# A change to a kernel

A Trainium2 kernel in raw Bass. Each change is traced through the code before it is run; then its result is given, and at the end why.

## The inputs

From the reference program:

~~~python
kernel_name = 'mk_gnn_preln_d2_gnn_r8_2edf58'
~~~

The reference program's inputs, by name, type and shape:

~~~text
x: float32 [12500, 32]
src: int32 [400000]
dst: int32 [400000]
edge_attr_3: float32 [400000, 3]
edge_weight: float32 [400000]
L0_gnn_Wq: float32 [32, 32]
L0_gnn_Wk: float32 [32, 32]
L0_gnn_Wv: float32 [32, 32]
L0_gnn_Wo: float32 [32, 32]
L1_gnn_w1: float32 [1, 64]
L1_gnn_b1: float32 [64]
L1_gnn_w2: float32 [64, 384]
L1_gnn_b2: float32 [384]
~~~

## The kernel

This version passes the check below. Parts that the changes do not touch are left out, as marked.

~~~python
from contextlib import ExitStack
from math import pi, sqrt
import concourse.bass as bass
from concourse import mybir
FP32 = mybir.dt.float32
BF16 = mybir.dt.bfloat16
FP16 = mybir.dt.float16
I32 = mybir.dt.int32
U32 = mybir.dt.uint32
ALU = mybir.AluOpType
ACT = mybir.ActivationFunctionType
AX = mybir.AxisListType
P = 128
NODES, EDGES, D = 12500, 400000, 32
HEADS, DH = 4, 8
BLOCKS = 98
NODES_PAD = P * BLOCKS
GROUP = 4
# ... lines 19 to 21 left out
T = 54
SLOTS = 3132
CHUNKS = SLOTS // T
PAIRS = CHUNKS // 2
EDGES_PAD = P * SLOTS
TRI = 3
SIX = 2 * TRI
PACKS = 3
PACK = T // PACKS
HALF = PACK // 2 * P
PIECE = T * P // 4
TOP = float(1 << 14)
# ... lines 34 to 45 stand in the diff
HC = DH + 1
SUMS = HEADS * HC
HID = 64
VU = 8
JC = 16
COLS = 32
FOLDS = (3, 2, 3) * PACKS
# ... lines 53 to 62 left out
def spread_front(ap, n):
    return ap.rearrange("p (o a) -> p o a", o=1).to_broadcast([ap.shape[0], n, ap.shape[1]])
def chain(engine, done, base=0):
    count = [0]
    def settle():
        engine.wait_ge(done, base + count[0])
    def step(instruction, hold=True):
        count[0] += 1
        instruction.then_inc(done, 1)
        if hold:
            settle()
    step.count, step.settle = count, settle
    return step
def own_block(engine):
    engine.addr_align(alignment=256, offset=0, max_nops=0)
# ... lines 78 to 90 left out
def build_identity(pool, step, ident):
    step(pool.memset(ident[:, :], 0.0))
    step(pool.affine_select(out=ident[:, :], in_=ident[:, :], compare_op=ALU.not_equal, fill=1.0,
                            base=0, pattern=[[-1, P]], channel_multiplier=1))
# ... lines 95 to 104 left out
    step(nc.vector.scalar_tensor_tensor(out=h, in0=h, scalar=0.0, in1=spread(var[:, :], D),
                                        op0=ALU.max, op1=ALU.mult))
def prologue(nc, a, k):
    with ExitStack() as ctx:
        sb = lambda name, shape, dt=FP32: ctx.enter_context(nc.sbuf_tensor(name, shape, dt))
        pb = lambda name, shape, dt=FP32: ctx.enter_context(nc.psum_tensor(name, shape, dt))
        sem = lambda name: ctx.enter_context(nc.semaphore(name))
# ... lines 112 to 114 left out
        zeros = sb("zeros", [P, SLOTS])
# ... lines 116 to 147 left out
        q_filled = sem("q_filled")
        pool_done, vec_done, act_done = sem("pool_done"), sem("vec_done"), sem("act_done")
        consts_ready, root_asked, root_done = sem("consts_ready"), sem("root_asked"), sem("root_done")
        staged, turned, hT_ready, projected, q_out, kv_out = (sem(n) for n in (
            "staged", "turned", "hT_ready", "projected", "q_out", "kv_out"))
        onehots, counted, rows_asked, ends_loaded = (sem(n) for n in ("onehots", "counted", "rows_asked", "ends_loaded"))
        rows_here = [sem(f"rows_here{i}") for i in range(PARTS)]
        first_asked, q_spread, tables, ptr_out, table_asked = (sem(n) for n in (
            "first_asked", "q_spread", "tables", "ptr_out", "table_asked"))
        own_here, qfirst_here, lns = sem("own_here"), sem("qfirst_here"), sem("lns")
        hT_free = sem("hT_free")
        with nc.Block(no_gpsimd_drain=True) as block:
            @block.sync
            def _(sp):
# ... lines 162 to 166 left out
                        sp.dma_start(wqkv[j * D:(j + 1) * D, j, n * D:(n + 1) * D], a[w]).then_inc(w_loaded, 16)
                dst = a["dst"].rearrange("(p s) -> p s", s=SLOTS)
                with nc.allow_non_contiguous_dma(reason="one word per partition"):
# ... lines 170 to 175 stand in the diff
                sp.dma_start(a["q"].rearrange("(p b) c -> p b c", b=BLOCKS), q[:, 0:BLOCKS, :]).then_inc(tables, 16)
                sp.wait_ge(table_asked, 1)
                sp.dma_start(a["ptr"].rearrange("(p b) c -> p b c", b=BLOCKS), pair[:, :, :]).then_inc(ptr_out, 16)
# ... lines 179 to 181 left out
            def _(pool):
                step = chain(pool, pool_done)
                nc.gpsimd.iota(starts_i[:, :], pattern=[[BLOCKS, P + 1]], base=0, channel_multiplier=0).then_inc(consts_ready, 1)
                nc.gpsimd.iota(lows_i[:, :], pattern=[[1, BB]], base=0, channel_multiplier=0).then_inc(consts_ready, 1)
                nc.gpsimd.iota(nid_i[:, :], pattern=[[1, BB]], base=0, channel_multiplier=BLOCKS).then_inc(consts_ready, 1)
                nc.gpsimd.iota(edge_i[:, :], pattern=[[0, 1]], base=0, channel_multiplier=SLOTS).then_inc(consts_ready, 1)
# ... lines 188 to 197 left out
                pool.wait_ge(q_filled, 16 * D)
                pool.wait_ge(q_out, TURNS)
                for b in range(BLOCKS):
                    if b == BLOCKS - 10:
# ... lines 202 to 205 left out
                        nc.gpsimd.indirect_dma_start(own[:, :], None, a["ptr"], mine_at).then_inc(own_here, 16)
                        nc.gpsimd.indirect_dma_start(k["q_first"][:, :], None, a["q"], mine_at).then_inc(qfirst_here, 16)
                    if (b + 1) % PART == 0 or b == 0:
                        pool.wait_ge(first_asked, (b + 1) // PART + 1)
                    nc.gpsimd.indirect_dma_start(
                        a["qexp"], bass.IndirectOffsetOnAxis(ap=first_i[:, b:b + 1].bitcast(U32), axis=0),
                        q[:, b, :], None, bounds_check=EDGES_PAD - 1, oob_is_err=False).then_inc(q_spread, 16)
                pool.wait_ge(q_spread, 16 * BLOCKS)
                pool.wait_ge(qfirst_here, 16)
            @block.scalar
            def _(act):
# ... lines 217 to 223 stand in the diff
                with act.Fori(0, TURNS) as i:
                    act.wait_ge(turned, i + 1)
                    nc.scalar.activation(hT[:, :, :].rearrange("p g n -> p (g n)"),
                                         psT[:, :, :].rearrange("p a n -> p (a n)")[:, 0:BATCH * P],
                                         ACT.Copy).then_inc(hT_ready, 1)
                    act.wait_ge(projected, i + 1)
                    nc.scalar.activation(
                        q[:, bass.ds(i * (BATCH * GROUP), BATCH * GROUP), :].rearrange("p (g j) c -> p g j c", j=GROUP),
                        psM[:, :, 0:GROUP * 3 * D].rearrange("p g (j c) -> p g j c", j=GROUP)[:, :, :, 0:D],
                        ACT.Copy, scale=1.0 / sqrt(DH)).then_inc(q_out, 1)
            @block.tensor
            def _(pe):
                pe.wait_ge(onehots, 1)
                for s in range(SC_):
                    nc.tensor.matmul(psC[:, 0:BB], above[:, s, 0:P], ones[:, :], start=(s == 0), stop=False)
                    last = nc.tensor.matmul(psC[:, 0:BB], here[:, s, :], less[:, s, :], start=False, stop=(s == SC_ - 1))
                last.then_inc(counted, 1)
                pe.wait_ge(w_loaded, 16 * GROUP * 3)
                pe.wait_ge(pool_done, 4)
                with pe.Fori(0, TURNS) as i:
                    pe.wait_ge(staged, i + 1)
                    for g in range(BATCH):
                        last = nc.tensor.transpose(psT[:, (g * P) // 512, (g * P) % 512:(g * P) % 512 + P],
# ... lines 247 to 249 left out
                    for g in range(BATCH):
                        last = nc.tensor.matmul(psM[:, g, 0:GROUP * 3 * D], hT[:, g, :],
# ... lines 252 to 254 left out
            def _(vec):
# ... lines 256 to 288 left out
                for g in range(PARTS):
# ... lines 290 to 295 left out
                    lo, hi, at = ptr[:, part_lo:part_hi], ptr[:, part_lo + 1:part_hi + 1], slice(part_lo, part_hi)
# ... lines 297 to 301 left out
                lo, hi = ptr[:, 0:BLOCKS], ptr[:, 1:BB]
# ... lines 303 to 322 left out
def attention(nc, a, k):
    with ExitStack() as ctx:
        sb = lambda name, shape, dt=FP32: ctx.enter_context(nc.sbuf_tensor(name, shape, dt))
        sem = lambda name: ctx.enter_context(nc.semaphore(name))
        T1 = T + 1
        src_i = [sb(f"src_i{b}", [P, T], I32) for b in range(2)]
# ... lines 329 to 332 left out
        same = sb("same", [P, T1])
# ... lines 334 to 336 left out
        psQ, psD = (ctx.enter_context(nc.psum_tensor(n, [P, 2048], FP32)) for n in ("psQ", "psD"))
# ... lines 338 to 348 left out
        frame = [sb(f"frame_out{b}", [P, T, 9]) for b in range(2)]
        sgn, inv, xy = sb("sgn", [P, T]), sb("inv", [P, T]), sb("xy", [P, T])
        zrow = sb("zrow", [2, STATE])
        w1, b1, scale = sb("w1", [P, 1]), sb("b1", [P, 1]), sb("scale", [P, 1])
# ... lines 353 to 357 left out
        src_loaded, dst_loaded, attr_loaded, q_loaded, kv_here, stored = (
            [sem(f"{n}{b}") for b in range(2)] for n in ("src_loaded", "dst_loaded", "attr_loaded", "q_loaded", "kv_here", "stored"))
        kv_free, dst_free, attr_free, q_free = (sem(n) for n in ("kv_free", "dst_free", "attr_free", "q_free"))
        flags_ready, spread_ready, q_scanned, exps_asked, exps_ready = (sem(n) for n in (
            "flags_ready", "spread_ready", "q_scanned", "exps_asked", "exps_ready"))
        sums_ready, sums_copied, rn_asked, rn_ready = (sem(n) for n in ("sums_ready", "sums_copied", "rn_asked", "rn_ready"))
        frame_ready, frame_free = sem("frame_ready"), sem("frame_free")
# ... lines 365 to 368 left out
        vec_done, zrow_set, chunk_begun = sem("vec_done2"), sem("zrow_set"), sem("chunk_begun")
        edges = lambda name: a[name].rearrange("(p s) -> p s", s=SLOTS)
        with nc.Block(no_gpsimd_drain=True) as block:
            @block.sync
            def _(sp):
                base = a["dst_ext"]
                before = base[0:EDGES_PAD].rearrange("(p s) -> p s", s=SLOTS)
# ... lines 376 to 436 left out
            def _(pe):
                pe.wait_ge(scale_steps, 1)
                for j in range(3):
                    turn = nc.tensor.matmul(psD[0:1, j * P:(j + 1) * P], tops[:, j:j + 1], k["ident"][:, :], start=True, stop=True)
# ... lines 441 to 487 left out
            def _(vec):
# ... lines 489 to 522 left out
                with vec.Fori(0, PAIRS) as i:
                    step = chain(vec, vec_done, base + i * (2 * steps))
                    for b in range(2):
# ... lines 526 to 536 left out
                        step(v.tensor_copy(k["same"][:, bass.ds(i * 2 + b, 1), :].rearrange("p c t -> p (c t)"), same[:, :]))
# ... lines 538 to 561 left out
                        flat = lambda x: x[:, :, :].rearrange("p c t -> p (c t)")
# ... lines 563 to 589 left out
def node_attention(nc, a, k):
    with ExitStack() as ctx:
        sb = lambda name, shape, dt=FP32: ctx.enter_context(nc.sbuf_tensor(name, shape, dt))
        pb = lambda name, shape, dt=FP32: ctx.enter_context(nc.psum_tensor(name, shape, dt))
        sem = lambda name: ctx.enter_context(nc.semaphore(name))
        per_turn = BATCH * GROUP
        blocks_of = lambda i: min(per_turn, BLOCKS - i * per_turn)
        tail = sb("tail", [P, 3, SUMS])
        rows = sb("rows", [SUMS, 3, P])
# ... lines 599 to 615 left out
        wo_loaded, tail_ready, turned, rows_ready, ex_asked, ex_done, carry_ready, carry_back = (sem(n) for n in (
# ... lines 617 to 621 left out
        vec_done, pool_done = sem("vec_done3"), sem("pool_done3")
        with nc.Block(no_gpsimd_drain=True) as block:
# ... lines 624 to 663 left out
            def _(pe):
                pe.wait_ge(tail_ready, 1)
                for n in range(3):
                    last = nc.tensor.transpose(psA[0:SUMS, n, :], tail[:, n, :], ident[:, :])
# ... lines 668 to 672 left out
                for i in range(TURNS):
                    pe.wait_ge(staged, i + 1)
                    for g in range(BATCH):
                        last = nc.tensor.transpose(psT[:, g // 4, (g % 4) * P:(g % 4 + 1) * P], stage[:, g, :], ident[:, :])
                    last.then_inc(stage_turned, 1)
                    pe.wait_ge(hT_ready, i + 1)
                    for g in range(BATCH):
                        last = nc.tensor.matmul(psM[:, g // 4, (g % 4) * P:(g % 4 + 1) * P], hT[:, g, :],
# ... lines 681 to 683 left out
            def _(vec):
# ... lines 685 to 720 left out
                for i in range(TURNS):
# ... lines 722 to 737 left out
                    step(v.tensor_copy(turned_hs[:, at, 0:VU], hs[:, at, 0:VU]))
                    step(v.tensor_copy(turned_hs[:, at, VU:D].rearrange("p b (i u) -> p b u i", i=3),
                                       hs[:, at, VU:D].rearrange("p b (u i) -> p b u i", i=3)))
                    vec.sem_inc(h_ready, 1)
def tensor_product(nc, a, k):
    with ExitStack() as ctx:
# ... lines 744 to 750 stand in the diff
        whigh, wlow = sb("whigh", [P, 384], FP16), sb("wlow", [P, 384], FP16)
# ... lines 752 to 777 stand in the diff
            "radial_ready", "prod_done", "prod_ready", "sum_ready", "sum_free"))
        ops_copied, turned_ready, turned_copied, ops_free, flags_ready, red_free, scanned, run_copied = (sem(n) for n in (
            "ops_copied", "turned_ready", "turned_copied", "ops_free", "flags_ready4", "red_free", "scanned", "run_copied"))
        seeded, vec_done, chunk_begun = sem("seeded"), sem("vec_done4"), sem("chunk_begun4")
        with nc.Block(no_gpsimd_drain=True) as block:
            @block.sync
            def _(sp):
                sources = a["src"].rearrange("(p s) -> p s", s=SLOTS)
                frames = a["frame"].rearrange("(p s) c -> p (s c)", s=SLOTS)
                def load_src(b, at):
                    sp.dma_start(src_i[b][:, :], sources[:, bass.ds(at, T)]).then_inc(src_loaded[b], 16)
                def load_frame(b, at):
                    sp.dma_start(frame[b][:, :, :].rearrange("p t c -> p (t c)"), frames[:, bass.ds(at * 9, 9 * T)]).then_inc(frame_here[b], 16)
                def stack_up(r, pack, chunk, h, first=False):
                    if not first:
                        sp.wait_ge(radial_ready, (pack - 1) * GPP)
                    cols = slice(h * 2 * HALF, (h + 1) * 2 * HALF)
                    sp.dma_start(stack[:, r, :], a["hid"][bass.ds(chunk * P, P), cols]).then_inc(stacked[r], 16)
                    sp.dma_start(capped[0:HID, r, :], a["hid"][bass.ds(chunk * P, HID), cols]).then_inc(stacked[r], 16)
# ... lines 797 to 800 left out
                sp.dma_start(raw[0:HID, 1, :], a["w2"]).then_inc(w_loaded, 16)
                sp.dma_start(raw[HID:P, 1, :], a["b2"].to_broadcast([HID, 384])).then_inc(w_loaded, 16)
# ... lines 803 to 806 left out
                def body(i, last):
                    for b in range(2):
                        c1 = i * 2 + b + 1
                        if not (last and b == 1):
                            for h in range(PACKS):
                                pack = (b + 1) * PACKS + h
                                stack_up(pack % 2, i * (2 * PACKS) + pack, i * 2 + (b + 1), h)
                        if not last:
                            sp.wait_ge(frame_free, c1)
# ... lines 816 to 818 left out
            def _(pool):
                own_block(pool)
# ... lines 821 to 832 stand in the diff
                    pack, slot = g // GPP, g // GPP % 2
                    if g % GPP == 0:
                        pe.wait_ge(stacked[slot], (i + pack // 2) * 32 + 32)
                    pe.wait_ge(prod_done, 3 * (i * (2 * GPP) + g) + 3)
                    for t in range(TRI):
                        at = ((g % GPP) * TRI + t) * P
                        nc.tensor.matmul(psR[:, g % 2, t, 0:384], stack[:, slot, at:at + P], whigh[:, :], start=True, stop=False)
                        last_mm = nc.tensor.matmul(psR[:, g % 2, t, 0:384], capped[:, slot, at:at + P], wlow[:, :], start=False, stop=True)
                    last_mm.then_inc(radial_ready, 1)
                def sums(i, s):
                    r, q = s % 2, i * (2 * SPP) + s
                    pe.wait_ge(sum_free, q + 2)
                    pe.wait_ge(prod_done, q * 6 + 12)
# ... lines 846 to 851 left out
                    last_mm.then_inc(sum_ready, 1)
                pe.wait_ge(scales_steps, 1)
                nc.tensor.matmul(psS[0:1, 0:P], tops[:, :], ident[:, :], start=True, stop=True).then_inc(scales_back, 1)
                pe.wait_ge(scales_steps, 2)
                nc.tensor.matmul(psS[:, 0:3], ones_row[:, :], scales0[:, 1:4], start=True, stop=True).then_inc(scales_back, 1)
# ... lines 857 to 868 left out
            @block.scalar
            def _(act):
# ... lines 871 to 947 stand in the diff
                step(v.memset(zrow[:, :], 0.0))
# ... lines 949 to 955 stand in the diff
                    block_of = lambda lo, n: raw[:, x, lo:lo + n].rearrange("p (u v) -> p u v", u=VU)
                    r11 = raw[:, x, 192:384].rearrange("p (u v f) -> p u v f", u=VU, f=3)
                    to = new[:, x, 0:256].rearrange("p (j u) -> p u j", j=JC)
                    to_xy = new[:, x, 256:384].rearrange("p (j u) -> p u j", j=JC)
                    along, across = to[:, VU:2 * VU, VU:JC], to_xy[:, :, VU:JC]
                    for out_, frm, coef in (
                            (to[:, 0:VU, 0:VU], block_of(0, 64), N0 * C0),
# ... lines 963 to 990 left out
                step(v.tensor_tensor(wlow[0:HID, :], new[0:HID, 0, :], whigh[0:HID, :], ALU.subtract))
                bias, piece = new[HID:P, 1, :], new[HID:P, 0, :]
                step(v.tensor_scalar(bias, bias, scales[HID:P, 3:4], None, ALU.mult))
                step(v.memset(piece, 0.0))
                for j in range(3):
                    step(v.tensor_copy(wlow[HID:P, :], bias))
                    step(v.scalar_tensor_tensor(out=piece, in0=wlow[HID:P, :], scalar=ident[HID:P, HID + j:HID + j + 1], in1=piece, op0=ALU.mult, op1=ALU.add))
# ... lines 998 to 1097 stand in the diff
        pb = lambda name, shape, dt=FP32: ctx.enter_context(nc.psum_tensor(name, shape, dt))
        sem = lambda name: ctx.enter_context(nc.semaphore(name))
        per_turn = BATCH * GROUP
        blocks_of = lambda i: min(per_turn, BLOCKS - i * per_turn)
        tail, rows = sb("tail5", [P, 2, D]), sb("rows5", [D, 2, P])
# ... lines 1103 to 1106 left out
        tail_ready, turned, carry_ready, carry_back, patch_here, patch_ready, patched, x_ready, x_stored, vec_done = (
            sem(n) for n in ("tail_ready5", "turned5", "carry_ready5", "carry_back5", "patch_here5", "patch_ready5",
                             "patched5", "x_ready", "x_stored", "vec_done5"))
        sums_here = [sem(f"sums_here{i}") for i in range(TURNS)]
        with nc.Block(no_gpsimd_drain=True) as block:
# ... lines 1112 to 1120 left out
            def _(pool):
                nc.gpsimd.indirect_dma_start(patch[:, :], None, a["state2"], bass.IndirectOffsetOnAxis(
                    ap=k["end_i"][:, :].bitcast(U32), axis=0)).then_inc(patch_here, 16)
                pool.wait_ge(patch_ready, 1)
                nc.gpsimd.indirect_dma_start(a["state2"], bass.IndirectOffsetOnAxis(
                    ap=k["patch_i"][:, :].bitcast(U32), axis=0), patch[:, :], None,
                    bounds_check=EDGES_PAD - 1, oob_is_err=False).then_inc(patched, 16)
                pool.wait_ge(patched, 16)
                for b in range(BLOCKS):
                    nc.gpsimd.indirect_dma_start(state[:, b, :], None, a["state2"], bass.IndirectOffsetOnAxis(
                        ap=k["last_i"][:, b:b + 1].bitcast(U32), axis=0)).then_inc(sums_here[b // per_turn], 16)
            @block.tensor
            def _(pe):
                pe.wait_ge(tail_ready, 1)
                nc.tensor.transpose(psA[0:D, 0, :], tail[:, 0, :], k["ident"][:, :])
                nc.tensor.transpose(psA[0:D, 1, :], tail[:, 1, :], k["ident"][:, :]).then_inc(turned, 1)
                pe.wait_ge(carry_ready, 1)
                nc.tensor.transpose(psB[:, :], totals[:, 0:P], k["ident"][0:D, 0:D]).then_inc(carry_back, 1)
            @block.vector
# ... lines 1140 to 1146 stand in the diff
                step(v.tensor_copy(rows[:, :, :], psA[0:D, :, :]))
                step(v.memset(totals[:, 0:1], 0.0))
                step(v.tensor_tensor_scan(totals[:, 1:P + 1], rows[:, 1, :], rows[:, 0, :], 0.0, ALU.mult, ALU.add))
# ... lines 1150 to 1163 left out
def gnn_kernel(nc, a):
    with ExitStack() as ctx:
        sb = lambda name, shape, dt=FP32: ctx.enter_context(nc.sbuf_tensor(name, shape, dt))
# ... lines 1167 to 1176 left out
        k["same"] = sb("same_all", [P, CHUNKS, T + 1])
        k["tops0"] = sb("tops0", [1, 8])
        with ExitStack() as states:
            k["peak"] = states.enter_context(nc.sbuf_tensor("peak", [P, HEADS, T + 1], FP32))
# ... lines 1181 to 1187 stand in the diff
           L1_gnn_w1, L1_gnn_b1, L1_gnn_w2, L1_gnn_b2):
    import numpy as np
    import concourse.bacc as bacc
    from concourse.bass_utils import run_bass_kernel_spmd
    def padded(array, rows, value=0):
        array = np.asarray(array)
        fill = np.full((rows - array.shape[0],) + array.shape[1:], value, array.dtype)
# ... lines 1195 to 1220 left out
~~~

## The check

Each version is built for the chip and then run in the instruction-level simulator with its race detector on. The run must end, and the outputs must be finite and agree with the reference within bounds. A version can fail by a data race, a semaphore race, a deadlock, NaN or inf, wrong values, a read of memory that it has not written, or a refusal by the build. The simulator fills memory that was never written with NaN and refuses most reads of bytes that still belong to an earlier tile.

## Change 1, to the kernel above

~~~diff
--- before.py
+++ after.py
@@ -34,12 +34,15 @@
 GPC = T // TRI
 GPP = GPC // PACKS
 TWO_PACKS = CHUNKS * PACKS // 2
+TURN = 2 * PACKS
+SCANS = 4
 SPC = T // SIX
 SPP = SPC // PACKS
 ROWW = 128
 SP_, SC_ = 116, 27
 BB = BLOCKS + 1
 PARTS = 9
+FILLS = 11
 PART = BB // PARTS
 STATE = 40
 WEIGHT_AT = 1792
@@ -170,6 +173,9 @@
                     sp.dma_start(mine_i[:, :], dst[:, 0:1]).then_inc(ends_loaded, 16)
                     sp.dma_start(last_dst[:, :], dst[:, SLOTS - 1:SLOTS]).then_inc(ends_loaded, 16)
                     sp.dma_start(prev_dst[:, :], a["dst_ext"][0:EDGES_PAD].rearrange("(p s) -> p s", s=SLOTS)[:, 0:1]).then_inc(ends_loaded, 16)
+                rows = a["qexp"][0:EDGES_PAD, :].rearrange("(p s) c -> p (s c)", s=SLOTS)
+                for j in range(FILLS, D):
+                    sp.dma_start(rows[:, j * SLOTS:(j + 1) * SLOTS], zeros[:, :]).then_inc(q_filled, 16)
                 sp.wait_ge(q_out, TURNS)
                 sp.wait_ge(kv_out, TURNS)
                 sp.dma_start(a["kv"].rearrange("(p b) c -> p b c", b=BLOCKS), kv[:, 0:BLOCKS, :]).then_inc(tables, 16)
@@ -217,7 +223,7 @@
                 step = chain(act, act_done)
                 act.wait_ge(pool_done, 1)
                 rows = a["qexp"][0:EDGES_PAD, :].rearrange("(p s) c -> p (s c)", s=SLOTS)
-                for j in range(D):
+                for j in range(FILLS):
                     act.dma_start(rows[:, j * SLOTS:(j + 1) * SLOTS], zeros[:, :]).then_inc(q_filled, 16)
                 act.wait_ge(root_asked, 1)
                 nc.scalar.activation(var[:, :], var[:, :], ACT.Sqrt).then_inc(root_done, 1)
@@ -744,7 +750,7 @@
         sb = lambda name, shape, dt=FP32: ctx.enter_context(nc.sbuf_tensor(name, shape, dt))
         pb = lambda name, shape, dt=FP32: ctx.enter_context(nc.psum_tensor(name, shape, dt))
         sem = lambda name: ctx.enter_context(nc.semaphore(name))
-        T1 = T + 1
+        P1 = PACK + 1
         GC = SIX * COLS
         stack = sb("stack", [P, 2, 2 * HALF], FP16)
         capped = sb("capped", [P, 2, 2 * HALF], FP16)
@@ -752,26 +758,26 @@
         tops, tops0, scales0, scales = sb("tops4", [P, 1]), k["tops0"], sb("scales0", [1, 4]), sb("scales", [P, 4])
         ones_row = sb("ones_row4", [1, P])
         src_i = [sb(f"src4_{b}", [P, T], I32) for b in range(2)]
-        feat = [sb(f"feat{b}", [P, T, D]) for b in range(2)]
+        feat = [sb(f"feat{h}", [P, PACK, D]) for h in range(PACKS)]
         frame = [sb(f"frame{b}", [P, T, 9]) for b in range(2)]
-        ops = [sb(f"ops{b}", [P, T, 3 * JC]) for b in range(2)]
-        parts = sb("parts", [P, T, 3, 3 * VU])
+        ops = [sb(f"ops{b}", [P, PACK, 3 * JC]) for b in range(2)]
+        parts, back = sb("parts", [P, PACK, 3, 3 * VU]), sb("back", [P, PACK, 3, 3 * VU])
         prod = [sb(f"prod{r}", [P, SIX, JC, COLS]) for r in range(2)]
-        red = [sb(f"red{b}", [P, T, COLS]) for b in range(2)]
-        seed, run = sb("seed", [P, D, T1]), k["run"]
-        out = sb("out4", [P, T, D])
-        raw, new = (out[:, :, :].rearrange("p t c -> p (t c)")[:, n * 768:(n + 1) * 768].rearrange("p (x c) -> p x c", x=2) for n in range(2))
+        red = [sb(f"red{b}", [P, PACK, COLS]) for b in range(2)]
+        seed, run = sb("seed", [P, D, P1]), k["run"]
+        out = sb("out4", [P, PACK, D])
+        raw, new = sb("raw4", [P, 2, 384]), sb("new4", [P, 2, 384])
         zrow = sb("zrow4", [1, D])
         ident = k["ident"]
         psR = pb("psR", [P, 2, TRI, 512])
         psS = pb("psS", [P, 512])
         psF = pb("psF", [P, 512])
-        same_c = psF[:, 0:VU * T1].rearrange("p (c t) -> p c t", t=T1)
-        axes = psF[:, 0:9 * T].rearrange("p (t n i) -> p t n i", n=3, i=3)
+        axes = [psF[:, b * 9 * PACK:(b + 1) * 9 * PACK] for b in range(2)]
+        same_c = psF[:, 18 * PACK:18 * PACK + VU * P1].rearrange("p (c t) -> p c t", t=P1)
         w_loaded, zrow_set, rows_set = sem("w_loaded4"), sem("zrow_set4"), sem("rows_set")
         scales_steps, scales_back = sem("scales_steps"), sem("scales_back")
-        src_loaded, feat_here, frame_here, stacked = ([sem(f"{n}{b}") for b in range(2)] for n in (
-            "src_loaded4", "feat_here", "frame_here", "stacked"))
+        src_loaded, frame_here, stacked = ([sem(f"{n}{b}") for b in range(2)] for n in ("src_loaded4", "frame_here", "stacked"))
+        feat_here = [sem(f"feat_here{h}") for h in range(PACKS)]
         feat_free, frame_free, stored = sem("feat_free"), sem("frame_free4"), sem("stored4")
         axes_ready, axes_read = sem("axes_ready"), sem("axes_read")
         radial_ready, prod_done, prod_ready, sum_ready, sum_free = (sem(n) for n in (
@@ -821,12 +827,13 @@
                 with pool.Fori(0, PAIRS) as i:
                     for b in range(2):
                         pool.wait_ge(src_loaded[b], i * 16 + 16)
-                        pool.wait_ge(feat_free, i * 2 + b + 1)
-                        pool.sem_inc(chunk_begun, 1)
-                        for t in range(T):
-                            nc.gpsimd.indirect_dma_start(
-                                feat[b][:, t, :], None, a["h2"],
-                                bass.IndirectOffsetOnAxis(ap=src_i[b][:, t:t + 1].bitcast(U32), axis=0)).then_inc(feat_here[b], 16)
+                        for h in range(PACKS):
+                            pool.wait_ge(feat_free, i * TURN + b * PACKS + h + 1)
+                            pool.sem_inc(chunk_begun, 1)
+                            for t in range(PACK):
+                                nc.gpsimd.indirect_dma_start(
+                                    feat[h][:, t, :], None, a["h2"],
+                                    bass.IndirectOffsetOnAxis(ap=src_i[b][:, h * PACK + t:h * PACK + t + 1].bitcast(U32), axis=0)).then_inc(feat_here[h], 16)
             @block.tensor
             def _(pe):
                 def radial(i, g):
@@ -871,77 +878,77 @@
                 act.wait_ge(zrow_set, 1)
                 act.dma_start(a["state2"][EDGES_PAD:EDGES_PAD + 1, :], zrow[:, :]).then_inc(stored, 16)
                 sources = a["src"].rearrange("(p s) -> p s", s=SLOTS)
-                def show_axes(b, copies, last_use):
-                    act.wait_ge(axes_read, copies)
-                    nc.scalar.activation(psF[:, 0:9 * T], frame[b][:, :, :].rearrange("p t c -> p (t c)"), ACT.Copy).then_inc(axes_ready, 1)
-                    if last_use:
-                        act.wait_ge(axes_ready, copies + 1)
+                def show_axes(i, j, waits=True):
+                    if j % PACKS == 0:
+                        act.wait_ge(frame_here[j // PACKS % 2], i * 16 + j // TURN * 16 + 16)
+                    if waits:
+                        act.wait_ge(axes_read, i * TURN + j - 1)
+                    at = j % PACKS * PACK
+                    nc.scalar.activation(axes[j % 2], frame[j // PACKS % 2][:, at:at + PACK, :].rearrange("p t c -> p (t c)"), ACT.Copy).then_inc(axes_ready, 1)
+                    if j % PACKS == PACKS - 1:
+                        act.wait_ge(axes_ready, i * TURN + j + 1)
                         act.sem_inc(frame_free, 1)
-                def scalars(b, c):
-                    act.wait_ge(feat_here[b], (c - b) * (8 * T) + 16 * T)
-                    act.wait_ge(ops_free, c + 1)
-                    nc.scalar.activation(ops[b][:, :, 0:VU], feat[b][:, :, 0:VU], ACT.Copy).then_inc(ops_copied, 1)
-                def turned(b, c):
-                    act.wait_ge(turned_ready, c + 1)
-                    nc.scalar.activation(ops[b][:, :, JC:JC + VU], ops[b][:, :, 2 * JC + VU:3 * JC], ACT.Copy, scale=-1.0).then_inc(turned_copied, 1)
-                    nc.scalar.activation(ops[b][:, :, 2 * JC:2 * JC + VU], ops[b][:, :, JC + VU:2 * JC], ACT.Copy).then_inc(turned_copied, 1)
-                def seed_scalars(b, c):
-                    act.wait_ge(sum_free, c * SPC + SPC + 2)
-                    act.wait_ge(scanned, c * (D // VU) + 1)
-                    nc.scalar.activation(seed[:, 0:VU, 1:T1], red[b][:, :, 0:VU].rearrange("p t u -> p u t"), ACT.Copy).then_inc(seeded, 1)
-                def flags(c, reads):
-                    act.wait_ge(axes_read, reads)
-                    nc.scalar.activation(same_c, spread_front(k["same"][:, bass.ds(c, 1), :].rearrange("p c t -> p (c t)"), VU), ACT.Copy).then_inc(flags_ready, 1)
-                def store(c, at):
-                    act.wait_ge(scanned, c * (D // VU) + (D // VU) + 1)
-                    act.wait_ge(stored, c * 16 + 16)
-                    nc.scalar.activation(out[:, :, :], run[:, :, 1:T1].rearrange("p c t -> p t c"), ACT.Copy).then_inc(run_copied, 1)
-                    act.wait_ge(run_copied, c + 2)
-                    act.dma_start(a["state2"][0:EDGES_PAD, :].rearrange("(p s) c -> p (s c)", s=SLOTS)[:, bass.ds(at * D, T * D)],
+                def scalars(i, j):
+                    act.wait_ge(feat_here[j % PACKS], i * (2 * 16 * PACK) + (j // PACKS + 1) * (16 * PACK))
+                    act.wait_ge(ops_free, i * TURN + j + 1)
+                    nc.scalar.activation(ops[j % 2][:, :, 0:VU], feat[j % PACKS][:, :, 0:VU], ACT.Copy).then_inc(ops_copied, 1)
+                def turned(i, j):
+                    act.wait_ge(turned_ready, i * TURN + j + 1)
+                    o = ops[j % 2]
+                    nc.scalar.activation(o[:, :, JC:JC + VU], o[:, :, 2 * JC + VU:3 * JC], ACT.Copy, scale=-1.0).then_inc(turned_copied, 1)
+                    nc.scalar.activation(o[:, :, 2 * JC:2 * JC + VU], o[:, :, JC + VU:2 * JC], ACT.Copy).then_inc(turned_copied, 1)
+                def evict(i, j, s):
+                    if s == 0:
+                        act.wait_ge(red_free, i * TURN + j + 1)
+                    act.wait_ge(sum_ready, i * (TURN * SPP) + j * SPP + s + 1)
+                    nc.scalar.activation(red[j % 2][:, s * SIX:(s + 1) * SIX, :].rearrange("p t c -> p (t c)"),
+                                         psS[:, 0:GC], ACT.Copy, scale=scales[:, 2:3]).then_inc(sum_free, 1)
+                def seeds(i, j):
+                    act.wait_ge(sum_free, i * (TURN * SPP) + j * SPP + SPP + 2)
+                    act.wait_ge(scanned, i * (TURN * SCANS) + j * SCANS + 1)
+                    nc.scalar.activation(seed[:, 0:VU, 1:P1], red[j % 2][:, :, 0:VU].rearrange("p t u -> p u t"), ACT.Copy).then_inc(seeded, 1)
+                    at = j % PACKS * PACK + 1
+                    nc.scalar.activation(same_c[:, :, 1:P1], spread_front(
+                        k["same"][:, bass.ds(i * 2 + j // PACKS, 1), at:at + PACK].rearrange("p c t -> p (c t)"), VU), ACT.Copy).then_inc(flags_ready, 1)
+                def store(i, j):
+                    act.wait_ge(scanned, i * (TURN * SCANS) + j * SCANS + SCANS + 1)
+                    act.wait_ge(stored, i * (TURN * 16) + j * 16 + 16)
+                    nc.scalar.activation(out[:, :, :], run[:, :, 1:P1].rearrange("p c t -> p t c"), ACT.Copy).then_inc(run_copied, 1)
+                    act.wait_ge(run_copied, i * TURN + j + 2)
+                    act.dma_start(a["state2"][0:EDGES_PAD, :].rearrange("(p s) c -> p (s c)", s=SLOTS)[:, bass.ds(i * (TURN * PACK * D) + j * (PACK * D), PACK * D)],
                                   out[:, :, :].rearrange("p t c -> p (t c)")).then_inc(stored, 16)
                 act.wait_ge(rows_set, 1)
-                act.wait_ge(frame_here[0], 16)
-                nc.scalar.activation(psF[:, 0:9 * T], frame[0][:, :, :].rearrange("p t c -> p (t c)"), ACT.Copy).then_inc(axes_ready, 1)
+                show_axes(0, 0, waits=False)
                 scalars(0, 0)
                 turned(0, 0)
                 def body(i, first, last):
-                    for b in range(2):
-                        c = i * 2 + b
-                        at = i * (2 * T) + b * T
-                        more = not (last and b == 1)
-                        for s in range(SPC):
-                            if s == 0:
-                                act.wait_ge(red_free, c + 1)
-                            if s == 4 and not (first and b == 0):
-                                flags(c - 1, c * 2 + 1)
-                            if s == 5 and more:
-                                act.wait_ge(scanned, c * (D // VU) + 1)
-                                act.wait_ge(frame_here[1 - b], (c + b) * 8 + 16)
-                                show_axes(1 - b, c * 2 + 1, False)
-                            act.wait_ge(sum_ready, c * SPC + s + 1)
-                            nc.scalar.activation(red[b][:, s * SIX:(s + 1) * SIX, :].rearrange("p t c -> p (t c)"),
-                                                 psS[:, 0:GC], ACT.Copy, scale=scales[:, 2:3]).then_inc(sum_free, 1)
-                            if s == 0 and not last:
-                                act.dma_start(src_i[b][:, :], sources[:, bass.ds(at + 2 * T, T)]).then_inc(src_loaded[b], 16)
-                            if s == 0 and not (first and b == 0):
-                                show_axes(1 - b, c * 2, True)
-                                seed_scalars(1 - b, c - 1)
-                            if s == 5 and not (first and b == 0):
-                                store(c - 1, at - T)
-                            if s == 5 and more:
-                                scalars(1 - b, c + 1)
-                            if s == 7 and more:
-                                turned(1 - b, c + 1)
+                    for j in range(TURN):
+                        begun, more = not (first and j == 0), not (last and j == TURN - 1)
+                        if begun:
+                            evict(i, j - 1, SPP - 1)
+                            seeds(i, j - 1)
+                        if more:
+                            show_axes(i, j + 1, waits=begun)
+                        evict(i, j, 0)
+                        if more:
+                            scalars(i, j + 1)
+                        if begun:
+                            store(i, j - 1)
+                        evict(i, j, 1)
+                        if j % PACKS == PACKS - 1 and not last:
+                            b = j // PACKS
+                            act.dma_start(src_i[b][:, :], sources[:, bass.ds(i * (2 * T) + (b + 2) * T, T)]).then_inc(src_loaded[b], 16)
+                        if more:
+                            turned(i, j + 1)
                 pairs_apart(act, body)
-                show_axes(1, CHUNKS * 2 - 1, True)
-                seed_scalars(1, CHUNKS - 1)
-                flags(CHUNKS - 1, CHUNKS * 2)
-                store(CHUNKS - 1, SLOTS - T)
-                act.wait_ge(stored, 16 * (CHUNKS + 1))
+                evict(PAIRS - 1, TURN - 1, SPP - 1)
+                seeds(PAIRS - 1, TURN - 1)
+                store(PAIRS - 1, TURN - 1)
+                act.wait_ge(stored, 16 * (CHUNKS * PACKS + 1))
             @block.vector
             def _(vec):
                 v = nc.vector
-                for primed, n in ((feat_free, 2), (prod_done, 6), (sum_free, 2), (ops_free, 2),
+                for primed, n in ((feat_free, PACKS), (prod_done, 6), (sum_free, 2), (ops_free, 2),
                                   (red_free, 2), (scanned, 1), (run_copied, 1)):
                     vec.sem_inc(primed, n)
                 step = chain(vec, vec_done)
@@ -949,7 +956,8 @@
                 vec.sem_inc(zrow_set, 1)
                 step(v.memset(capped[HID:P, :, :], TOP))
                 step(v.memset(ones_row[:, :], 1.0))
-                step(v.memset(run[:, :, T:T1], 0.0))
+                step(v.memset(run[:, :, PACK:P1], 0.0))
+                step(v.memset(same_c, 0.0))
                 vec.sem_inc(rows_set, 1)
                 vec.wait_ge(w_loaded, 64)
                 for x in range(2):
@@ -998,100 +1006,101 @@
                     step(v.tensor_tensor(bias, bias, wlow[HID:P, :], ALU.subtract))
                 step(v.tensor_copy(wlow[HID:P, :], piece))
                 vec.sem_inc(scales_steps, 1)
-                def components(step, b, c, n, copies):
-                    def add_up(n):
-                        return v.tensor_reduce(ops[b][:, :, n * JC + VU:(n + 1) * JC], parts[:, :, n, :].rearrange("p t (i u) -> p t u i", i=3), axis=AX.X, op=ALU.add)
-                    if n < 3:
-                        if n == 0:
-                            vec.wait_ge(feat_here[b], (c - b) * (8 * T) + 16 * T)
-                            vec.wait_ge(axes_ready, copies)
+                def rotate(step, i, j):
+                    f = feat[j % PACKS]
+                    vec.wait_ge(feat_here[j % PACKS], i * (2 * 16 * PACK) + (j // PACKS + 1) * (16 * PACK))
+                    vec.wait_ge(axes_ready, i * TURN + j + 1)
+                    for n in range(3):
                         step(v.tensor_tensor(parts[:, :, n, :].rearrange("p t (i u) -> p t i u", i=3),
-                                             feat[b][:, :, VU:D].rearrange("p t (i u) -> p t i u", i=3),
-                                             axes[:, :, n, :].rearrange("p t (i o) -> p t i o", o=1).to_broadcast([P, T, 3, VU]), ALU.mult), hold=False)
-                        return
+                                             f[:, :, VU:D].rearrange("p t (i u) -> p t i u", i=3),
+                                             frame_of(j, n).rearrange("p t (i o) -> p t i o", o=1).to_broadcast([P, PACK, 3, VU]), ALU.mult), hold=False)
+                def operands(step, i, j):
                     step.settle()
-                    if n == 3:
-                        vec.sem_inc(axes_read, 1)
-                        vec.wait_ge(ops_copied, c + 1)
-                        vec.sem_inc(feat_free, 1)
-                        step(add_up(0), hold=False)
-                        step(add_up(1), hold=False)
-                    else:
-                        add_up(2).then_inc(turned_ready, 1)
-                def products(b, c, s):
-                    r, q = (b * SPC + s) % 2, c * SPC + s
+                    vec.wait_ge(ops_copied, i * TURN + j + 1)
+                    vec.sem_inc(feat_free, 1)
+                    add_up = lambda n: v.tensor_reduce(ops[j % 2][:, :, n * JC + VU:(n + 1) * JC], parts[:, :, n, :].rearrange("p t (i u) -> p t u i", i=3),
+                                                       axis=AX.X, op=ALU.add)
+                    step(add_up(0), hold=False)
+                    step(add_up(1), hold=False)
+                    add_up(2).then_inc(turned_ready, 1)
+                def frame_of(j, n):
+                    return axes[j % 2].rearrange("p (t n i) -> p t n i", n=3, i=3)[:, :, n, :]
+                def products(i, j, s):
+                    q = i * (TURN * SPP) + j * SPP + s
+                    r = (j * SPP + s) % 2
                     vec.wait_ge(sum_free, q + 1)
                     if s == 0:
-                        vec.wait_ge(turned_ready, c + 1)
+                        vec.wait_ge(turned_ready, i * TURN + j + 1)
                     for half in range(2):
                         g = 2 * s + half
                         ts = slice(g * TRI, (g + 1) * TRI)
-                        vec.wait_ge(radial_ready, c * GPC + g + 1)
+                        vec.wait_ge(radial_ready, i * (TURN * GPP) + j * GPP + g + 1)
                         to = prod[r][:, half * TRI:(half + 1) * TRI, :, :]
                         for lo, n, frm in ((0, 2 * VU, 0), (2 * VU, VU, 256), (3 * VU, VU, 256)):
                             x = max(0, lo // VU - 1)
                             if s == 0 and half == 0 and x == 1:
-                                vec.wait_ge(turned_copied, c * 2 + 2)
+                                vec.wait_ge(turned_copied, i * (TURN * 2) + j * 2 + 2)
                             v.tensor_tensor(to[:, :, :, lo:lo + n], psR[:, g % 2, :, frm:frm + n * JC].rearrange("p t (j u) -> p t j u", j=JC),
-                                            ops[b][:, ts, x * JC:(x + 1) * JC].rearrange("p t (j o) -> p t j o", o=1).to_broadcast([P, TRI, JC, n]),
+                                            ops[j % 2][:, ts, x * JC:(x + 1) * JC].rearrange("p t (j o) -> p t j o", o=1).to_broadcast([P, TRI, JC, n]),
                                             ALU.mult).then_inc(prod_done, 1)
-                def fold(b, c, s):
-                    r, q = (b * SPC + s) % 2, c * SPC + s
+                def fold(i, j, s):
+                    q = i * (TURN * SPP) + j * SPP + s
+                    r = (j * SPP + s) % 2
                     vec.wait_ge(prod_done, q * 6 + 12)
                     v.tensor_tensor(prod[r][:, :, 0:FOLDS[s], :], prod[r][:, :, 0:FOLDS[s], :], prod[r][:, :, JC // 2:JC // 2 + FOLDS[s], :], ALU.add).then_inc(prod_ready, 1)
-                def finish(step, b, c, n, copies):
-                    flat = lambda x, lo, hi: x[:, lo:hi, :].rearrange("p c t -> p (c t)")
-                    if n < 3:
-                        if n == 0:
-                            vec.wait_ge(sum_free, c * SPC + SPC + 2)
-                            vec.wait_ge(axes_ready, copies)
-                        step(v.tensor_tensor(parts[:, :, n, :].rearrange("p t (o u) -> p t o u", o=3),
-                                             red[b][:, :, (n + 1) * VU:(n + 2) * VU].rearrange("p t (o u) -> p t o u", o=1).to_broadcast([P, T, 3, VU]),
-                                             axes[:, :, n, :].rearrange("p t (i o) -> p t i o", o=1).to_broadcast([P, T, 3, VU]), ALU.mult), hold=False)
-                        return
+                def rotate_back(step, i, j):
+                    vec.wait_ge(sum_free, i * (TURN * SPP) + j * SPP + SPP + 2)
+                    for n in range(3):
+                        step(v.tensor_tensor(back[:, :, n, :].rearrange("p t (o u) -> p t o u", o=3),
+                                             red[j % 2][:, :, (n + 1) * VU:(n + 2) * VU].rearrange("p t (o u) -> p t o u", o=1).to_broadcast([P, PACK, 3, VU]),
+                                             frame_of(j, n).rearrange("p t (i o) -> p t i o", o=1).to_broadcast([P, PACK, 3, VU]), ALU.mult), hold=False)
+                def add_back(step, i, j):
                     step.settle()
-                    if n == 3:
-                        vec.sem_inc(axes_read, 1)
-                        vec.sem_inc(red_free, 1)
-                    elif n == 4:
-                        vec.wait_ge(scanned, c * (D // VU) + 1)
-                        step(v.tensor_copy(seed[:, :, 0], run[:, :, T]), hold=False)
-                        step(v.tensor_reduce(seed[:, VU:D, 1:T1].rearrange("p x t -> p t x"),
-                                             parts[:, :, :, :].rearrange("p t n x -> p t x n"), axis=AX.X, op=ALU.add), hold=False)
-                    else:
-                        if n == 5:
-                            vec.wait_ge(seeded, c + 1)
-                            vec.wait_ge(flags_ready, c + 1)
-                            vec.wait_ge(run_copied, c + 1)
-                        for kind in range((n - 5) * 2, (n - 5) * 2 + 2):
-                            lo = kind * VU
-                            v.tensor_tensor_scan(flat(run, lo, lo + VU), flat(same_c, 0, VU),
-                                                 flat(seed, lo, lo + VU), 0.0, ALU.mult, ALU.add).then_inc(scanned, 1)
-                for n in range(5):
-                    components(step, 0, 0, n, 1)
-                base, per_chunk = step.count[0], 10
-                of_finish = 5
-                before = {1: (0, 1), 2: (2,), 3: (3, 4), 4: (5, 6)}
-                ahead = {5: (0,), 6: (1, 2), 7: (3,), 8: (4,)}
+                    vec.sem_inc(axes_read, 1)
+                    vec.sem_inc(red_free, 1)
+                    vec.wait_ge(scanned, i * (TURN * SCANS) + j * SCANS + 1)
+                    step(v.tensor_copy(seed[:, :, 0], run[:, :, PACK]), hold=False)
+                    turn = lambda n: back[:, :, n, :].rearrange("p t x -> p x t")
+                    step(v.tensor_tensor(seed[:, VU:D, 1:P1], turn(0), turn(1), ALU.add))
+                    step(v.tensor_tensor(seed[:, VU:D, 1:P1], seed[:, VU:D, 1:P1], turn(2), ALU.add), hold=False)
+                def scan(step, i, j):
+                    flat = lambda x, lo: x[:, lo:lo + VU, :].rearrange("p c t -> p (c t)")
+                    step.settle()
+                    vec.wait_ge(seeded, i * TURN + j + 1)
+                    vec.wait_ge(flags_ready, i * TURN + j + 1)
+                    vec.wait_ge(run_copied, i * TURN + j + 1)
+                    for kind in range(SCANS):
+                        v.tensor_tensor_scan(flat(run, kind * VU), flat(same_c, 0), flat(seed, kind * VU), 0.0, ALU.mult, ALU.add).then_inc(scanned, 1)
+                rotate(step, 0, 0)
+                operands(step, 0, 0)
+                base, per_pack, of_finish = step.count[0], 11, 6
                 def body(i, first, last):
-                    step = chain(vec, vec_done, base + i * (2 * per_chunk) - (0 if first else of_finish))
-                    for b in range(2):
-                        c = i * 2 + b
-                        for s in range(SPC):
-                            products(b, c, s)
-                            if not (first and b == 0):
-                                for n in before.get(s, ()):
-                                    finish(step, 1 - b, c - 1, n, c * 2 + 1)
-                            if not (last and b == 1):
-                                for n in ahead.get(s, ()):
-                                    components(step, 1 - b, c + 1, n, c * 2 + 2)
-                            fold(b, c, s)
+                    step = chain(vec, vec_done, base + i * (TURN * per_pack) - (0 if first else of_finish))
+                    for j in range(TURN):
+                        begun, more = not (first and j == 0), not (last and j == TURN - 1)
+                        products(i, j, 0)
+                        fold(i, j, 0)
+                        products(i, j, 1)
+                        if begun:
+                            rotate_back(step, i, j - 1)
+                        fold(i, j, 1)
+                        if begun:
+                            add_back(step, i, j - 1)
+                        products(i, j, 2)
+                        if more:
+                            rotate(step, i, j + 1)
+                        fold(i, j, 2)
+                        if begun:
+                            scan(step, i, j - 1)
+                        if more:
+                            operands(step, i, j + 1)
                         vec.sem_inc(ops_free, 1)
                 pairs_apart(vec, body)
-                step = chain(vec, vec_done, base + (CHUNKS - 1) * per_chunk)
-                for n in range(7):
-                    finish(step, 1, CHUNKS - 1, n, CHUNKS * 2)
-                vec.wait_ge(run_copied, CHUNKS + 1)
+                step = chain(vec, vec_done, base + (CHUNKS * PACKS - 1) * per_pack)
+                rotate_back(step, PAIRS - 1, TURN - 1)
+                add_back(step, PAIRS - 1, TURN - 1)
+                scan(step, PAIRS - 1, TURN - 1)
+                vec.wait_ge(run_copied, CHUNKS * PACKS + 1)
 def node_sums(nc, a, k):
     with ExitStack() as ctx:
         sb = lambda name, shape, dt=FP32: ctx.enter_context(nc.sbuf_tensor(name, shape, dt))
@@ -1140,7 +1149,7 @@
             def _(vec):
                 v = nc.vector
                 step = chain(vec, vec_done)
-                step(v.tensor_copy(tail[:, 0, :], k["run"][:, :, T]))
+                step(v.tensor_copy(tail[:, 0, :], k["run"][:, :, PACK]))
                 step(v.tensor_copy(tail[:, 1, :], k["whole"][:, :].to_broadcast([P, D])))
                 vec.sem_inc(tail_ready, 1)
                 vec.wait_ge(turned, 1)
@@ -1181,7 +1190,7 @@
             k["sums"] = states.enter_context(nc.sbuf_tensor("sums", [P, SUMS, T + 1], FP32))
             attention(nc, a, k)
             node_attention(nc, a, k)
-        k["run"] = sb("run", [P, D, T + 1])
+        k["run"] = sb("run", [P, D, PACK + 1])
         tensor_product(nc, a, k)
         node_sums(nc, a, k)
 def kernel(x, src, dst, edge_attr_3, edge_weight, L0_gnn_Wq, L0_gnn_Wk, L0_gnn_Wv, L0_gnn_Wo,
~~~

### Trace

1. Hunks in order.
- Constants: `TURN` = 6, `SCANS` = 4, `FILLS` = 11. Derived: `PACK` = 18, `GPP` = 6, `SPP` = 3.
- Prologue sync: new DMAs j = 11..31 read `zeros`, write `qexp`, increment `q_filled`.
- Prologue scalar: the zero fills shrink to j = 0..10.
- `tensor_product` buffers: `feat` ×3, `ops`, `red`, `seed`, `out` per pack; new `back`, `raw4`, `new4`; `axes[0..1]` and `same_c` side by side in `psF`; `feat_here` ×3.
- Pool: gathers per pack; `feat_free` wait and `chunk_begun` increment per pack.
- Scalar: per-pack `show_axes`, `scalars`, `turned`, `evict`, `seeds`, `store`; the `src_i` reload moves.
- Vector priming: `feat_free` = 3; `memset(same_c, 0.0)` added.
- Vector: `rotate`, `operands`, `rotate_back`, `add_back`, `scan`; `per_pack` = 11.
- `node_sums` reads `run[:, :, PACK]`; `run` becomes [P, 32, 19].

2. Fill count. 11 + 21 = 32 DMAs × 16 = 512, matching `pool.wait_ge(q_filled, 16 * D)`. Columns 0..32·3132 are each written once. Only the full total is waited on, so two issuers are harmless.

3. Who writes `zeros` before the sync engine reads it? The scalar engine guards its fills with `act.wait_ge(pool_done, 1)` directly before them, which points to the pool's first chained step as the writer (pool lines 188 to 197 are left out). The new sync fills carry no wait in the hunk. The printed sync lines before them are weight loads and the `ends_loaded` DMAs, none a wait; `sp.wait_ge(q_out, TURNS)` comes after. Sync lines 162 to 166 are left out; one or two are the loop headers for `j` and `n, w`, the rest is unseen. The Trainium skill, "Trainium Architecture — The Big Picture", states that engines run independently and are ordered only by semaphores. On the printed lines the guard stayed on the scalar engine while 21 reads moved to another, so the write of `zeros` and these reads are unordered.

4. `psF` layout. `axes[0]` = columns 0..161, `axes[1]` = 162..323, `same_c` = 324..475 (8 × 19 = 152). All fit within 512, hence all lie in one bank. The Trainium skill, "PSUM — Partial Sum Buffer", states that two engines touching one bank and quadrant at once collide even on disjoint columns. So every scalar write to `psF` must be ordered against every vector read of it.

5. `show_axes` against vector reads. For pack n = 6i + j (j the argument) it waits `axes_read >= n - 1`. `axes_read` rises once per `add_back`, after `step.settle()`: `add_back(m)` makes it m + 1. So the write of pack n follows `add_back(n-2)`, in vector iteration n−1. That settle covers `rotate_back(n-2)` and `rotate(n-1)`. For the same bytes (`axes[n % 2]`) this suffices. The remaining `psF` readers of iteration n−1 are `rotate(n)`, which waits `axes_ready >= n + 1`, and `scan(n-2)` behind it. `scan(n-3)` is covered by `seeds(n-2)`, which precedes on the scalar queue and waits `scanned >= 4(n-2) + 1`. For n = 1, `waits=False`: `show_axes(0, 1)` is issued after `turned(0, 0)`, which waits `turned_ready >= 1`, raised after the settle of `rotate(0, 0)`. These accesses are ordered.

6. The `same_c` write in `seeds(j-1)`. Scalar iteration j: `evict(j-1, 2)`, then `seeds(j-1)` waits `sum_free >= 3(j-1) + 5` and `scanned >= 4(j-1) + 1`, then writes `seed`, then writes `same_c[:, :, 1:P1]`. Vector iteration j: `rotate_back(j-1)` waits the same `sum_free >= 3(j-1) + 5` and reads `frame_of(j-1, n)` in `psF`. For j = 1 both are released by `sum_free` = 5. The old `flags` held `act.wait_ge(axes_read, reads)`; `seeds` has no such wait. Does the vector side wait for the write? `products(j, 1)` waits `sum_free >= 3j + 2`, again 5, and `radial_ready`; the printed waits in `radial` and `sums` are `stacked`, `prod_done`, `sum_free`. `flags_ready` is awaited only in `scan`, later. `turned_copied` awaited in `products(j, 0)` comes from `turned(j)`, issued before `seeds(j-1)`. No printed chain orders the scalar write at columns 324..475 with the vector read of columns 0..161 of the same bank. This is a bank conflict possible from pack 1 onward.

7. Vector chain count. Before the loop `rotate` 3 + `operands` 2 lie in `base`. A full iteration: `rotate_back` 3, `add_back` 3, `rotate` 3, `operands` 2 = 11. First iteration omits 6. After trip 0: 5 + 55 = 60 = 66 − 6, the base for i = 1. End: 174 iterations give 174·11 − 6 − 5 = 173·11, which equals `(CHUNKS * PACKS - 1) * per_pack`. The counts agree.

8. `feat`. Pool pack n waits `feat_free >= n + 1`; primed 3, `operands(m)` raises it to m + 4, so pack 3 follows `operands(0)`, after the settle and `ops_copied >= 1`. `feat_here[h]` gains 288 per use, 576 per trip. j = 0: 288; j = 3: 576; j = 6 at i = 0: 864, equal to i = 1, j = 0. The next gather cannot begin before both readers have passed. Consistent.

9. `src_i` reload at j = 2 into `src_i[0]`. The readers are the gathers of packs 0..2; the scalar engine has waited `feat_here` in full for each (`scalars(0)`, `scalars(1)`, `scalars(2)`) earlier. Offset at i = 27, b = 1: 3024 + 54 = 3078, ending at 3132. In range.

10. Frames. `frame_here` waits: j = 0 → slot 0, 16; j = 3 → slot 1, 16; j = 6 → slot 0, 32. `frame_free` rises once per chunk, matching `sp.wait_ge(frame_free, c1)`. `chunk_begun` now rises three times per chunk; its waiter, if any, is left out (lines 816 to 818).

11. Negative j. `evict(i, -1, 2)` waits `sum_ready >= 18i`, `red[-1 % 2]` = `red[1]`. `seeds(i, -1)` uses chunk 2i − 1, `at` = 37, columns 37..54 of 55. `store(i, -1)` offsets 576(6i − 1). All name pack 6i − 1.

12. Scan semantics. Column 0 of `same_c` is zeroed once; `seed[:, :, 0]` takes `run[:, :, PACK]` after `scanned >= 4j + 1`; `run[:, :, 18]` is zeroed initially. The memset writes fp32 to PSUM from the vector engine, a legal write, and `rows_set` orders it before the first `show_axes`. `add_back` holds between its two adds. `red_free` does not await `seeded`, but `scan(j-1)` does, and `store(j-1)` waits for its `scanned` before `evict(j+1, 0)`. `stored` ends at 16·175 = 2800, matching one row store plus 174 packs. SBUF shrinks overall.

13. Weighing. Two unordered pairs stand on the printed lines. First met is the prologue read of `zeros` by the sync engine's DMAs without the `pool_done` wait, subject to the unseen sync lines; with the sync queue free of waits, it could also surface as a read before the write. Second is the `psF` bank conflict between `seeds` and `rotate_back`. Counts show no deadlock. The forecast is a data race.

Verdict before the run: it fails with a data race (chance of passing: 22 in 100).

### Result

The version failed with a data race.

~~~text
PsumBankConflict: PSUM bank conflict (core 0): DVE READ(psF) and the earlier Activation WRITE(psF) both use PSUM bank 7, partitions 0-31, and nothing orders them: the earlier instruction is Activation instruction #863 and engine DVE is only synchronized with Activation instructions through #861.
Prior Instruction I-4079 : ACT Activation out=[dt.float32@psF_set+325:[[512, 128], [19, 8], [1, 18]]] in=[dt.float32@same_all_set+1:[[3190, 128], [0, 8], [1, 18]], 0, 1, 0] func=ActivationFunctionType.Copy  update:S[flags_ready4]++1
Current Instruction I-4876 : DVE TensorTensor wait:S[sum_free]>=5 out=[dt.float32@back_set:[[1296, 128], [72, 18], [1, 24]]] in=[dt.float32@red0_set+8:[[576, 128], [32, 18], [0, 3], [1, 8]], dt.float32@psF_set:[[512, 128], [9, 18], [1, 3], [0, 8]]] op=AluOpType.mult  update:S[vec_done4]++1
~~~

## Why change 1 failed

Another version passed the same check. Against the failing version (the hunks that bear on the fault; 5 others are left out):

~~~diff
--- before.py
+++ after.py
@@ -772,14 +772,12 @@
         psR = pb("psR", [P, 2, TRI, 512])
         psS = pb("psS", [P, 512])
         psF = pb("psF", [P, 512])
-        axes = [psF[:, b * 9 * PACK:(b + 1) * 9 * PACK] for b in range(2)]
-        same_c = psF[:, 18 * PACK:18 * PACK + VU * P1].rearrange("p (c t) -> p c t", t=P1)
+        same_c = psF[:, 0:VU * P1].rearrange("p (c t) -> p c t", t=P1)
         w_loaded, zrow_set, rows_set = sem("w_loaded4"), sem("zrow_set4"), sem("rows_set")
         scales_steps, scales_back = sem("scales_steps"), sem("scales_back")
         src_loaded, frame_here, stacked = ([sem(f"{n}{b}") for b in range(2)] for n in ("src_loaded4", "frame_here", "stacked"))
         feat_here = [sem(f"feat_here{h}") for h in range(PACKS)]
         feat_free, frame_free, stored = sem("feat_free"), sem("frame_free4"), sem("stored4")
-        axes_ready, axes_read = sem("axes_ready"), sem("axes_read")
         radial_ready, prod_done, prod_ready, sum_ready, sum_free = (sem(n) for n in (
             "radial_ready", "prod_done", "prod_ready", "sum_ready", "sum_free"))
         ops_copied, turned_ready, turned_copied, ops_free, flags_ready, red_free, scanned, run_copied = (sem(n) for n in (
@@ -1024,7 +1010,8 @@
                     step(add_up(1), hold=False)
                     add_up(2).then_inc(turned_ready, 1)
                 def frame_of(j, n):
-                    return axes[j % 2].rearrange("p (t n i) -> p t n i", n=3, i=3)[:, :, n, :]
+                    at = j % PACKS * PACK
+                    return frame[j // PACKS % 2][:, at:at + PACK, n * 3:(n + 1) * 3]
                 def products(i, j, s):
                     q = i * (TURN * SPP) + j * SPP + s
                     r = (j * SPP + s) % 2
~~~

The pair is `seeds(0, 0)` and `rotate_back(step, 0, 0)`. I-4079 writes `same_c[:, :, 1:P1]` at `psF_set+325` (18·18 + 1) and increments `flags_ready`. I-4876 reads `frame_of(0, 0)` in `axes[0]` at column 0 and waits `sum_free >= 5` (0 + 3 + 2). The columns differ, but `psF` is 512 fp32 wide, one bank.

`evict(0, 0, 2)`, likely #861, raises `sum_free` to 5. That releases the vector read while the scalar engine goes on to the `seed` copy and then the `same_c` write, #863. Only `scan` waits on `flags_ready`, later. In the passing kernel, `flags` began with `act.wait_ge(axes_read, reads)`; `seeds` lost that wait.

The rule is in the Trainium skill, "PSUM — Partial Sum Buffer", and the message agrees: two engines must not touch one bank and quadrant unordered, even on disjoint columns. By that page an overlap on a chip raises `PSUM_COLLISION` and can corrupt the read, while a write that collided only with a read landed intact in its measurements (not run here).

The repair cures it. `axes` leaves `psF`, and `frame_of` returns `frame[j // PACKS % 2][:, at:at + PACK, n * 3:(n + 1) * 3]` from SBUF. The remaining readers of `psF` are the scans, which wait on `flags_ready`, while `seeds` waits on `scanned` for the previous scans.

The trace in hindsight. The forecast was right. Steps 4 and 6 found the reported pair, with the shared bank and `sum_free` = 5 correct; the write itself starts at column 325, since step 6's 324..475 is the whole of `same_c`. Step 13 ranked it wrongly: "First met is the prologue read of `zeros`" is false, since the first fault met was the `psF` conflict in `tensor_product`. Step 3, "these reads are unordered", rested on left-out sync and pool lines. The run cleared the prologue, and no printed hunk of the passing version touches the sync fills, so a left-out line likely orders them; that settles the doubt for the checker only. Step 10's doubt about `chunk_begun` also rested on left-out lines; the failing run got past the first pack without a fault there, and no printed hunk of the passing version touches the per-pack increment. The counts in steps 2, 5, 7 to 9, 11 and 12 recompute correctly.

To carry over. When a change places buffers side by side in one PSUM bank or merges helpers and drops a wait, pair every access by one engine, read or write, with every access to that bank and quadrant by another engine, whatever the columns. Two instructions on different engines released by the same semaphore value are not ordered with each other by it.
